# A change to a kernel

A Trainium2 kernel in raw Bass. Each change is traced through the code before it is run; then its result is given, and at the end why.

## The inputs

The reference program's inputs, by name, type and shape:

~~~text
L0_attn_a_x: float32 [8, 256, 128]
L0_attn_a_Wq: float32 [128, 128]
L0_attn_a_Wk: float32 [128, 128]
L0_attn_a_Wv: float32 [128, 128]
L0_attn_a_Wo: float32 [128, 128]
L0_attn_b_w_qkv: float32 [128, 3072]
L0_attn_b_w_out: float32 [1024, 128]
L0_ffn_gate_w: float32 [8, 128]
L0_ffn_gate_b: float32 [8]
L0_ffn_w1: float32 [8, 256, 128]
L0_ffn_b1: float32 [8, 256]
L0_ffn_w3: float32 [8, 256, 128]
L0_ffn_b3: float32 [8, 256]
L0_ffn_w2: float32 [8, 128, 128]
L0_ffn_b2: float32 [8, 128]
L0_ffn_sw1: float32 [256, 128]
L0_ffn_sb1: float32 [256]
L0_ffn_sw3: float32 [256, 128]
L0_ffn_sb3: float32 [256]
L0_ffn_sw2: float32 [128, 128]
L0_ffn_sb2: float32 [128]
L1_attn_a_W_Q: float32 [128, 128]
L1_attn_a_W_K: float32 [128, 128]
L1_attn_a_W_V: float32 [128, 128]
L1_attn_a_W_O: float32 [128, 128]
L1_attn_b_W_up: float32 [128, 256]
L1_attn_b_b_up: float32 [256]
L1_attn_b_conv_w: float32 [128, 3]
L1_attn_b_conv_b: float32 [128]
L1_attn_b_W_delta: float32 [128, 128]
L1_attn_b_b_delta: float32 [128]
L1_attn_b_W_B: float32 [128, 64]
L1_attn_b_b_B: float32 [64]
L1_attn_b_W_C: float32 [128, 64]
L1_attn_b_b_C: float32 [64]
L1_attn_b_A_log: float32 [128, 64]
L1_attn_b_D_skip: float32 [128]
L1_attn_b_W_down: float32 [128, 128]
L1_attn_b_b_down: float32 [128]
L1_ffn_gate_w: float32 [32, 128]
L1_ffn_w_gate_up: float32 [32, 128, 128]
L1_ffn_w_down: float32 [32, 64, 128]
L1_ffn_shared_w_gate_up: float32 [128, 128]
L1_ffn_shared_w_down: float32 [64, 128]
~~~

## The kernel

This version passes the check below. Parts that the changes do not touch are left out, as marked.

~~~python
from contextlib import ExitStack
import concourse.bass as bass
from concourse import mybir
LAYERS = 8
PASSES = 4
ALU = mybir.AluOpType
ACT = mybir.ActivationFunctionType
AX_X = mybir.AxisListType.X
F32 = mybir.dt.float32
BF16 = mybir.dt.bfloat16
F32R = mybir.dt.float32r
P = 128
T = 512
NT = T // P
L = 256
NB = T // L
H = 16
DA = 8
DB = 64
E0, K0 = 8, 2
E1, K1 = 32, 4
# ... lines 22 to 27 left out
    for name, width in parts:
# ... lines 29 to 50 left out
def up_tables():
    return [layout([(f"{w}{e}", P) for e in range(E0 + 1) for w in ("w1g", "w3g", "w1l", "w3l")]),
            layout([(f"{w}{p}", P) for p in range(E1 // 2) for w in ("g", "u")])]
class Core:
    def __init__(self, nc, ctx, const_in, half_in, weights_in, up_in):
        self.nc, self.ctx = nc, ctx
        self.const_in, self.half_in, self.weights_in, self.up_in = const_in, half_in, weights_in, up_in
        self.const_at, self.half_at, self.group_at = tables()
        sb = self.sb
        self.const = sb("const", [P, self.const_at[1]])
        self.half = sb("half", [P, self.half_at[1]], BF16)
        self.weights = {g: sb(f"weights{g}", [P, self.group_at[g][1]]) for g in (3, 4, 5)}
        self.up_at = up_tables()
        self.up_high, self.up_low, self.up_whole = {}, {}, {}
# ... lines 65 to 69 left out
        self.base = sb("base", [P, 2, E1])
        self.banks = ctx.enter_context(nc.psum_tensor("banks", [P, 8, 512], F32))
        self.bank = [self.banks[:, i, :] for i in range(8)]
        self.tokens = [ctx.enter_context(nc.semaphore(f"tokens{p}")) for p in range(PASSES)]
        self.half_loaded = ctx.enter_context(nc.semaphore("half_loaded"))
        self.loaded_first = ctx.enter_context(nc.semaphore("loaded_first"))
        self.loaded = ctx.enter_context(nc.semaphore("loaded"))
        self.w_loaded = [ctx.enter_context(nc.semaphore(f"w_loaded{g}")) for g in range(6)]
        self.up_loaded = [ctx.enter_context(nc.semaphore(f"up_loaded{n}")) for n in range(2)]
# ... lines 79 to 82 left out
    def sb(self, name, shape, dt=F32):
        return self.ctx.enter_context(self.nc.sbuf_tensor(name, shape, dt, side="left"))
    def hold_weights(self, ctx, groups):
        for g in groups:
            self.weights[g] = ctx.enter_context(
                self.nc.sbuf_tensor(f"weights{g}", [P, self.group_at[g][1]], F32, side="left"))
    def hold_up(self, ctx, n):
# ... lines 90 to 95 stand in the diff
    def room(self, number):
        home, side = ExitStack(), ("right", "left")[number % 2]
        def sb(name, shape, dt=F32):
            return home.enter_context(self.nc.sbuf_tensor(f"{name}_{number}", shape, dt, side=side))
        return home, sb
    def table(self, act, name):
        if self.table_set != name:
            act.preload_act_table_set(name)
            self.table_set = name
    def load_tables(self, sp):
        rest = self.const_at[0]["cosq"][0]
        sp.dma_start(self.weights[0][:], self.weights_in[0]).then_inc(self.w_loaded[0], 16)
        sp.dma_start(self.const[:, rest:], self.const_in[:, rest:]).then_inc(self.loaded, 16)
        sp.dma_start(self.up_whole[0][:], self.up_in[0]).then_inc(self.up_loaded[0], 16)
        sp.dma_start(self.half[:], self.half_in).then_inc(self.half_loaded, 16)
        for g in range(1, 6):
            sp.dma_start(self.weights[g][:], self.weights_in[g]).then_inc(self.w_loaded[g], 16)
    def c(self, name):
        at, width = self.const_at[0][name]
        return self.const[:, at:at + width]
    def h(self, name):
        at, width = self.half_at[0][name]
        return self.half[:, at:at + width]
    def w(self, g, name):
        at, width = self.group_at[g][0][name]
        return self.weights[g][:, at:at + width]
    def up_parts(self, n, name):
        at, width = self.up_at[n][0][name]
        return self.up_high[n][:, at:at + width], self.up_low[n][:, at:at + width]
    def semaphores(self, layer, names):
        self.generations.pop(0).close()
        self.generations.append(self.ctx.enter_context(ExitStack()))
        self.opened += 1
        return {n: self.generations[-1].enter_context(self.nc.semaphore(f"{layer}{self.opened}_{n}")) for n in names}
# ... lines 130 to 146 left out
        def link(ins):
            self.count += 1
            ins.then_inc(self.sem, 1)
            engine.wait_ge(self.sem, self.count)
        return link
class Following:
    def __init__(self, piece, engine, nxt, host):
        self.piece, self.engine, self.done = piece, engine, 0
        self.count = nxt.pieces if nxt else 0
        self.upto = nxt.within[host] if nxt else []
    def slot(self, n):
        while self.done < self.count and self.done < self.upto[n]:
            self.piece(self.engine, 0, self.done)
            self.done += 1
    def rest(self):
# ... lines 162 to 171 left out
def keep_clock(k, pe, n, bank=5):
    for _ in range(n):
        pe.matmul(k.bank[bank][:], k.h("identb"), k.half[:, 0:512], start=True, stop=True)
def turn_in(k, x_in, nxt):
# ... lines 176 to 178 left out
    with ExitStack() as ctx:
        tok = ctx.enter_context(nc.sbuf_tensor("tok_in", [P, PASSES, NT, P], F32, side="left"))
        block = ctx.enter_context(nc.Block(no_gpsimd_drain=True))
# ... lines 182 to 226 left out
def turn_out(k, x_out):
    nc = k.nc
    s = k.semaphores("turn_out", ["turned", "copied", "stored"])
    with ExitStack() as ctx:
        tok = ctx.enter_context(nc.sbuf_tensor("tok_out", [P, PASSES, NT, P], F32, side="left"))
        block = ctx.enter_context(nc.Block(no_gpsimd_drain=True))
# ... lines 233 to 255 left out
PREP = ["n_cent", "n_sq", "n_copy", "n_var", "n_ln", "n_rstd", "n_out", "x_high", "x_low"]
# ... lines 257 to 263 left out
def prepare_scalar(k, act, s, p, n):
    if n == 0:
# ... lines 266 to 269 left out
        act.activation(k.xc[:], k.bank[7][:], ACT.Copy).then_inc(s["n_copy"], 1)
    if n == 1:
        act.wait_ge(s["n_var"], p + 1)
        k.table(act, "natural_log_exp_and_others")
        act.activation(k.sq[:], k.bank[7][:], ACT.Ln, bias=k.c("eps")).then_inc(s["n_ln"], 1)
        act.wait_ge(s["n_ln"], p + 1)
        act.activation(k.sq[:], k.sq[:], ACT.Exp, scale=-0.5).then_inc(s["n_rstd"], 1)
def prepare_gpsimd(k, pool, s, p):
    pool.wait_ge(s["n_rstd"], p + 1)
    pool.tensor_tensor(k.xn[:, p % 2, :], k.xc[:], k.sq[:], ALU.mult).then_inc(s["n_out"], 1)
def cut_scalar(k, act, s, p, x_high):
    act.wait_ge(s["n_out"], p + 1)
    act.activation(x_high[:, p % 2, :], k.xn[:, p % 2, :], ACT.Copy).then_inc(s["x_high"], 1)
# ... lines 283 to 286 left out
ROUTE = ["logits", "r_diff", "r_exp", "r_mask", "r_count", "r_split", "r_turned", "r_rows"]
# ... lines 288 to 302 left out
def route_turn(k, pe, s, p, split):
    pe.wait_ge(s["r_split"], p + 1)
    rows = split.shape[2]
# ... lines 306 to 312 left out
def route_vector(k, dve, s, link, buf, p, n, experts, choices, bias, seg, cap):
    E = experts
# ... lines 315 to 319 left out
    cw = buf["cw"][:, :, 0:E]
    W = buf["cw"].shape[2]
# ... lines 322 to 361 left out
        link(dve.tensor_copy(part(0), buf["cw"][:]))
        link(dve.tensor_tensor(buf["rest"][:], buf["cw"][:], part(0), ALU.subtract))
        link(dve.tensor_copy(part(1), buf["rest"][:]))
        link(dve.tensor_tensor(buf["rest"][:], buf["rest"][:], part(1), ALU.subtract))
        dve.tensor_copy(part(2), buf["rest"][:]).then_inc(s["r_split"], 1)
    if n == 5:
        dve.wait_ge(s["r_turned"], p + 1)
        rows = 3 * W
        dve.tensor_copy(buf["rows"][0:rows, p % 2, :], k.bank[7][:].bitcast(BF16)[0:rows, 0:T]) \
# ... lines 371 to 376 left out
    buf["cw"], buf["rest"] = sb("r_cw", [P, NT, width]), sb("r_rest", [P, NT, width])
    buf["split"] = sb("r_split", [P, NT, 3 * width], BF16)
    buf["rows"] = sb("r_rows", [P, 2, T], BF16)
# ... lines 380 to 382 left out
def linear_attention(k, number):
    nc = k.nc
    G, N = 0, DA
    ALL = PASSES * N
    width, step = k.up_at[0][1], 4 * P
    cuts = [slice(at, at + step) for at in range(0, width, step)]
# ... lines 389 to 391 left out
    links = Chain(s["links"])
    home, sb = k.room(number)
    q, qn, kk = sb("lin_q", [P, T]), sb("lin_qn", [P, 2, T]), sb("lin_k", [P, 2, T])
    q_low, k_low = sb("lin_q_low", [P, T]), sb("lin_k_low", [P, T])
    ksum, prod, inv = sb("lin_ksum", [P, T]), sb("lin_prod", [P, T]), sb("lin_inv", [P, T])
# ... lines 397 to 421 left out
        link = links.on(act)
# ... lines 423 to 437 left out
    def gpsimd(pool, p, n):
        if n == 1:
            prepare_gpsimd(k, pool, s, p)
        if n == 4:
            pool.wait_ge(s["ksum"], p + 1)
            pool.tensor_tensor(prod[:], ksum[:], q[:], ALU.mult).then_inc(s["prod"], 1)
        if n == 6:
            pool.wait_ge(s["inv"], p + 1)
            pool.tensor_tensor(qn[:, p % 2, :], q[:], inv[:], ALU.mult).then_inc(s["qn"], 1)
# ... lines 447 to 473 left out
    def programs(nxt, block, kv, state, weighted):
# ... lines 475 to 521 left out
        def _(pool):
            follow = Following(nxt.gpsimd, pool, nxt, "lin")
            for g in range(ALL):
# ... lines 525 to 536 left out
                if e in (2, 5, 7) and p < 3:
                    i = 3 * p + (2, 5, 7).index(e)
                    pool.wait_ge(s["up_high"], i + 1)
                    pool.tensor_tensor(k.up_low[0][:, cuts[i]], k.up_whole[0][:, cuts[i]],
                                       k.up_high[0][:, cuts[i]].bitcast(F32), ALU.subtract).then_inc(s["up_low"], 1)
            follow.rest()
        @block.vector
        def _(dve):
            follow = Following(nxt.vector, dve, nxt, "lin")
            def residual(p):
                dve.wait_ge(s["y"], N * (p + 1))
                dve.tensor_tensor(k.x[:, p, :], k.x[:, p, :], k.bank[6][:], ALU.add).then_inc(s["done"], 1)
            for g in range(ALL):
                p, e = g // N, g % N
                dve.wait_ge(s["v"], g + 1)
                dve.tensor_tensor(kv[:, g % 2, :], k.bank[g % 2][:], kk[:, p % 2, :], ALU.mult).then_inc(s["kv"], 1)
# ... lines 553 to 566 left out
def biased_ffn(k, number):
    nc = k.nc
    G, N, W = 1, E0 + 1, E0 + 1
    CW = (4, 6)
    ALL = PASSES * N
    s = k.semaphores("ffn0", ["dve", "h", "cw", "h1", "h3", "gate", "linear", "tanh", "act", "down",
                              "cw_turned", "cw_rows", "summed", "done"] + PREP + ROUTE)
    w = lambda name: k.w(G, name)
    links = Chain(s["dve"])
    home, sb = k.room(number)
# ... lines 577 to 579 left out
    def tensor(pe, p, n):
        if n == 0:
            if p == 0:
                pe.wait_ge(k.loaded, 16)
                pe.wait_ge(k.half_loaded, 16)
                pe.wait_ge(k.w_loaded[G], 16)
# ... lines 586 to 599 left out
    def scalar(act, p, n):
# ... lines 601 to 608 left out
        if n == 8:
            act.wait_ge(s["cw_turned"], p + 1)
            act.activation(cwr[0:W, p % 2, :], k.bank[7][0:W, :], ACT.Copy).then_inc(s["cw_rows"], 1)
    def gpsimd(pool, p, n):
        if n == 2:
            prepare_gpsimd(k, pool, s, p)
    def vector(dve, p, n):
        link = links.on(dve)
        if n == 0 and p == 0:
            dve.wait_ge(k.w_loaded[G], 16)
# ... lines 619 to 626 left out
    def run(nxt):
        s1 = [sb(f"ffn0_s1{c}", [P, 2, T]) for c in "gl"]
        hg, hl = sb("ffn0_hg", [P, 2, T]), sb("ffn0_hl", [P, 2, T])
        th = sb("ffn0_th", [P, 2, T])
        p1 = sb("ffn0_p1", [P, T])
# ... lines 632 to 634 left out
    def programs(nxt, block, s1, hg, hl, th, p1, a):
# ... lines 636 to 639 left out
        def _(pe):
# ... lines 641 to 657 left out
            def spread_weights(g):
# ... lines 659 to 663 left out
                pe.matmul(k.bank[CW[g % 2]][:], k.h("sel0")[0:3 * W, e * P:(e + 1) * P], buf["rows"][0:3 * W, p % 2, :],
                          start=True, stop=True).then_inc(s["cw"], 1)
            def down(g):
                p, e = g // N, g % N
                pe.wait_ge(s["act"], g + 1)
                if e == 0 and p >= 1:
                    pe.wait_ge(s["done"], p)
                pe.matmul(k.bank[5][:], w(f"w2{e}"), a[:, g % 2, :], start=(e == 0), stop=False) \
                    .then_inc(s["down"], 1)
                if e == N - 1:
                    pe.wait_ge(s["cw_rows"], p + 1)
                    pe.matmul(k.bank[5][:], w("b2")[0:W, :], cwr[0:W, p % 2, :], start=False, stop=True) \
                        .then_inc(s["summed"], 1)
# ... lines 677 to 690 left out
        def _(act):
            follow = Following(nxt.scalar, act, nxt, "ffn0")
            act.wait_ge(k.w_loaded[G], 16)
            k.table(act, "exp_and_others")
            def first(g, c):
# ... lines 696 to 699 left out
                act.activation(s1[c][:, g % 2, :], k.bank[2 * c][:], ACT.Identity,
                               bias=w("b1" + "gl"[c])[:, e:e + 1]).then_inc(s["h1"], 1)
            first(0, 0)
            first(0, 1)
            for g in range(ALL):
# ... lines 705 to 707 left out
                act.wait_ge(s["gate"], g + 1)
                if g >= 2:
                    act.wait_ge(s["act"], g - 1)
                act.activation(th[:, g % 2, :], hg[:, g % 2, :], ACT.Tanh, scale=ALPHA / 2).then_inc(s["tanh"], 1)
# ... lines 712 to 719 left out
        def _(pool):
            follow = Following(nxt.gpsimd, pool, nxt, "ffn0")
            for g in range(ALL):
                pool.wait_ge(s["h3"], 2 * g + 1)
                pool.tensor_scalar(hg[:, g % 2, :], hg[:, g % 2, :], LIMIT, -BIG, ALU.min, ALU.max) \
                    .then_inc(s["gate"], 1)
# ... lines 726 to 734 left out
        def _(dve):
            link = links.on(dve)
            follow = Following(nxt.vector, dve, nxt, "ffn0")
            def hidden(g):
                e = g % N
                for c, h in enumerate((hg, hl)):
                    dve.wait_ge(s["h1"], 2 * g + c + 1)
                    dve.wait_ge(s["h"], 4 * g + 2 * c + 2)
                    dve.scalar_tensor_tensor(h[:, g % 2, :], k.bank[2 * c + 1][:], w("b3" + "gl"[c])[:, e:e + 1],
                                             s1[c][:, g % 2, :], ALU.add, ALU.mult).then_inc(s["h3"], 1)
            def residual(p):
                dve.wait_ge(s["summed"], p + 1)
                dve.tensor_tensor(k.x[:, p, :], k.x[:, p, :], k.bank[5][:], ALU.add).then_inc(s["done"], 1)
            hidden(0)
            hidden(1)
            for g in range(ALL):
                dve.wait_ge(s["tanh"], g + 1)
                link(dve.scalar_tensor_tensor(p1[:], th[:, g % 2, :], 1.0, hg[:, g % 2, :], ALU.add, ALU.mult))
                dve.wait_ge(s["linear"], g + 1)
                link(dve.scalar_tensor_tensor(p1[:], hl[:, g % 2, :], 1.0, p1[:], ALU.add, ALU.mult))
                if g + 2 < ALL:
                    hidden(g + 2)
                dve.wait_ge(s["cw"], g + 1)
                if g >= 2:
                    dve.wait_ge(s["down"], g - 1)
                dve.tensor_tensor(a[:, g % 2, :], p1[:], k.bank[CW[g % 2]][:], ALU.mult).then_inc(s["act"], 1)
                dve.wait_ge(s["act"], g + 1)
                if g >= N and g % N == 0:
                    residual(g // N - 1)
                if g // N + 1 < PASSES:
                    vector(dve, g // N + 1, g % N)
                else:
                    follow.slot(g % N)
            residual(PASSES - 1)
            follow.rest()
    return Stage(s, home, N, {"lin": (1, 2, 3, 4, 5, 6, 7, 9), "wide": (0,) * 7 + (1, 3, 3, 3, 4, 4, 5, 7, 8)},
                 tensor, scalar, gpsimd, vector, run, prepared)
def rotary_attention(k, number):
    nc = k.nc
    G = 3
    NS = 4 * 2 * NB
    ALL = PASSES * NS
    RING, DEEP = 3, 3
# ... lines 778 to 784 stand in the diff
    table = lambda name: spread(k.c(name), [P, NB, L], 1)
    two = lambda ap: ap.rearrange("p (b t) -> p b t", b=NB)
    home, sb = k.room(number)
    vm = sb("rot_v_by_head", [P, 2, NT, H, 4 * DA])
    q, kk, km = sb("rot_q", [P, 2, T]), sb("rot_k", [P, T]), sb("rot_km", [P, 2, 4, T])
    t1, t2 = sb("rot_t1", [P, T]), sb("rot_t2", [P, T])
    def tensor(pe, p, n):
        if n == 6:
            if p == 0:
                pe.wait_ge(k.loaded, 16)
                pe.wait_ge(k.w_loaded[G], 16)
            if p >= 1:
                pe.wait_ge(s["vm"], p)
            if p >= 2:
                pe.wait_ge(s["done"], p - 1)
# ... lines 800 to 829 left out
    def gpsimd(pool, p, n):
        if n == 5 and p == 0:
            pool.memset(vm[:], 0.0).then_inc(s["cleared"], 1)
        if n == 8:
            prepare_gpsimd(k, pool, s, p)
        if n == 10:
            pool.wait_ge(s["roped"], 4 * p + 2)
            pool.tensor_tensor(q[:, p % 2, :], t1[:], t2[:], ALU.add).then_inc(s["q"], 1)
        if n == 12:
            pool.wait_ge(s["roped"], 4 * p + 4)
            pool.tensor_tensor(kk[:], t1[:], t2[:], ALU.add).then_inc(s["k"], 1)
            pool.wait_ge(s["k"], p + 1)
            for c in range(4):
                pool.tensor_scalar(km[:, p % 2, c, :], kk[:], k.c("rows")[:, c:c + 1], 1.0, ALU.mult, ALU.mult) \
                    .then_inc(s["km"], 1)
    def vector(dve, p, n):
        if 9 <= n < 13:
# ... lines 847 to 852 left out
            dve.tensor_tensor(two((t1, t2)[c % 2][:]), two(k.bank[7]), table(("cosq", "sinq", "cosk", "sink")[c]),
                              ALU.mult).then_inc(s["roped"], 1)
    def run(nxt):
        pin = sb("rot_pin", [P, RING, 2, 3 * P])
        pt = sb("rot_pt", [P, 2, 2, 3 * P])
        low = sb("rot_low", [P, RING, 2, 2])
        den, inv = sb("rot_den", [P, 2, NT, H]), sb("rot_inv", [P, NT, H])
        wide = sb("rot_wide", [P, NT, H, DA])
        shares, ot = sb("rot_shares", [P, T]), sb("rot_ot", [P, T])
# ... lines 862 to 864 left out
    def programs(nxt, block, pin, pt, low, den, inv, wide, shares, ot):
# ... lines 866 to 870 left out
        def _(pe):
            follow = Following(nxt.tensor, pe, nxt, "rot")
            def ahead(p, n):
# ... lines 874 to 876 left out
                if n == 6:
                    pe.wait_ge(s["vm"], PASSES)
                    pe.wait_ge(s["done"], PASSES - 1)
# ... lines 880 to 908 left out
            def weigh(i):
# ... lines 910 to 912 left out
                if i % NS == 0 and p >= 1:
                    pe.wait_ge(s["ot"], p)
# ... lines 915 to 922 left out
            def turn_shares(p):
                pe.wait_ge(s["wide"], p + 1)
# ... lines 925 to 931 left out
                ins.then_inc(s["wide_t"], 1)
            def output(p):
                pe.wait_ge(s["ot"], p + 1)
                pe.wait_ge(s["shares"], p + 1)
                pe.matmul(k.bank[7][:], w("wo"), ot[:], start=True, stop=True).then_inc(s["y"], 1)
            for i in range(ALL + DEEP):
                p, slot = i // NS, i % NS
# ... lines 939 to 944 left out
                if i < ALL:
                    ahead(p + 1, slot)
# ... lines 947 to 951 left out
            keep_clock(k, pe, WARM["residual"], bank=3)
        @block.scalar
        def _(act):
            follow = Following(nxt.scalar, act, nxt, "rot")
            def shared(p):
                act.wait_ge(s["wide_t"], p + 1)
                act.activation(shares[:], k.bank[7][:], ACT.Copy).then_inc(s["shares"], 1)
            for i in range(ALL):
                p, b, c, jj = stage(i)
                act.wait_ge(s["max"], i + 1)
                if i >= RING:
                    act.wait_ge(s["turned"], i - RING + 1)
                if i % NS == 0 and p >= 2:
                    act.wait_ge(s["inv"], p - 1)
                for m in range(2):
                    for t in range(2):
                        head = 4 * (2 * jj + m) + c
                        ins = act.activation(pin[:, i % RING, m, tiles[t]], k.bank[2 * (i % 2) + m][:, tiles[t]], ACT.Exp,
                                             bias=low[:, i % RING, t, m:m + 1],
# ... lines 971 to 975 left out
                    scalar(act, p + 1, i % NS)
                else:
                    follow.slot(i % NS)
            follow.rest()
            shared(PASSES - 1)
        @block.gpsimd
# ... lines 982 to 987 stand in the diff
            for p in range(PASSES):
                if p >= 1:
                    for n in range(NS):
                        gpsimd(pool, p, n)
                if p >= 1:
                    widen(p - 1)
                for i in (2 * p, 2 * p + 1):
                    cols = cuts[i]
                    pool.tensor_copy(k.up_high[1][:, cols], k.up_whole[1][:, cols]).then_inc(s["up_high"], 1)
# ... lines 997 to 1002 stand in the diff
        def _(dve):
            follow = Following(nxt.vector, dve, nxt, "rot")
            def ahead(p, n):
                if p < PASSES:
                    vector(dve, p, n)
                else:
                    follow.slot(n)
            def invert(p):
                dve.wait_ge(s["probs"], NS * (p + 1))
                if p >= 1:
                    dve.wait_ge(s["wide"], p)
                dve.reciprocal(inv[:], den[:, p % 2]).then_inc(s["inv"], 1)
            def normalise(p):
                dve.wait_ge(s["pv"], NS * (p + 1))
                dve.wait_ge(s["shares"], p + 1)
                if p >= 1:
                    dve.wait_ge(s["y"], p)
                dve.tensor_tensor(ot[:], k.bank[6][:], shares[:], ALU.mult).then_inc(s["ot"], 1)
            def residual(p):
                dve.wait_ge(s["y"], p + 1)
                dve.tensor_tensor(k.x[:, p, :], k.x[:, p, :], k.bank[7][:], ALU.add).then_inc(s["done"], 1)
            for i in range(ALL + DEEP):
                p, slot = i // NS, i % NS
                if p >= 1 and slot == DEEP and i < ALL:
                    normalise(p - 1)
                if p >= 1 and slot == 5:
                    residual(p - 1)
# ... lines 1030 to 1051 left out
def wide_attention(k, number):
    nc = k.nc
    G, HP = 2, H // 2
    NS = HP * NB
    ALL = PASSES * NS
    RING = 3
    s = k.semaphores("wide", ["proj", "moved", "v", "v_in", "scores", "max", "probs", "rden", "scaled", "turned",
                              "pt", "pv", "ot", "y", "done"] + PREP)
    at, _ = k.group_at[G][0]["wqkv"]
    wcol = lambda n: k.weights[G][:, at + n * P:at + (n + 1) * P]
    pair_of = lambda i: (i // NS, i % NS // NB, i % NB)
    home, sb = k.room(number)
# ... lines 1064 to 1094 left out
    def move(act, n):
# ... lines 1096 to 1099 left out
        act.activation(part[:, r, :], k.bank[7][:], ACT.Copy,
                       scale=float(DB) ** -0.5 if n % 2 == 0 else 1.0).then_inc(s["moved"], 1)
# ... lines 1102 to 1108 left out
    def tensor(pe, p, n):
        if n == 0:
            pe.wait_ge(k.w_loaded[G], 16)
# ... lines 1112 to 1123 left out
    def gpsimd(pool, p, n):
        if n == 2:
            prepare_gpsimd(k, pool, s, 0)
# ... lines 1127 to 1129 left out
    def run(nxt):
        pin = sb("wide_pin", [P, RING, 2, T])
        pt = sb("wide_pt", [P, 2, 2, T])
        low, den, rden = sb("wide_low", [P, RING, 4]), sb("wide_den", [P, RING, 4]), sb("wide_rden", [P, RING, 4])
        ot = sb("wide_ot", [P, HP, T])
        with nc.Block(no_gpsimd_drain=True) as block:
            programs(nxt, block, pin, pt, low, den, rden, ot)
    def programs(nxt, block, pin, pt, low, den, rden, ot):
# ... lines 1138 to 1141 left out
        def _(pe):
            follow = Following(nxt.tensor, pe, nxt, "wide")
# ... lines 1144 to 1148 left out
            def scores(i):
# ... lines 1150 to 1154 left out
                for t in range(2):
                    for m in range(2):
                        rows = slice(64 * m, 64 * m + 64)
# ... lines 1158 to 1171 left out
            def weigh(i):
# ... lines 1173 to 1175 left out
                if b == 0 and i >= 2:
                    pe.wait_ge(s["ot"], i // 2)
                if i % NS == 0 and p >= 1:
                    pe.wait_ge(s["done"], p)
# ... lines 1180 to 1184 left out
            def output(p):
                pe.wait_ge(s["ot"], HP * (p + 1))
# ... lines 1187 to 1224 left out
        def _(act):
            follow = Following(nxt.scalar, act, nxt, "wide")
            move(act, 2)
            for i in range(ALL + 2):
# ... lines 1229 to 1231 left out
                if i < ALL:
                    act.wait_ge(s["max"], i + 1)
                    if i >= RING:
                        act.wait_ge(s["turned"], i - RING + 1)
                    for m in range(2):
                        for t in range(2):
                            cols, n = slice(t * L, (t + 1) * L), 2 * m + t
                            ins = act.activation(pin[:, i % RING, m, cols], k.bank[2 * (i % 2) + m][:, cols], ACT.Exp,
                                                 bias=low[:, i % RING, n:n + 1],
# ... lines 1241 to 1248 left out
                if i >= 2 and i % 2 == 1:
# ... lines 1250 to 1253 left out
                    act.activation(ot[:, pair % HP, :], k.bank[6][:], ACT.Copy).then_inc(s["ot"], 1)
# ... lines 1255 to 1271 left out
        def _(dve):
            follow = Following(nxt.vector, dve, nxt, "wide")
            def residual(p):
                dve.wait_ge(s["y"], p + 1)
                dve.tensor_tensor(k.x[:, p, :], k.x[:, p, :], k.bank[6][:], ALU.add).then_inc(s["done"], 1)
            def invert(i):
                dve.wait_ge(s["probs"], i + 1)
                dve.reciprocal(rden[:, i % RING, :], den[:, i % RING, :]).then_inc(s["rden"], 1)
            for i in range(ALL + 2):
# ... lines 1281 to 1289 left out
                if i < ALL:
                    dve.wait_ge(s["scores"], i + 1)
                    dve.tensor_reduce(low[:, i % RING, :],
# ... lines 1293 to 1298 left out
                if p == PASSES - 1:
                    follow.slot(at_slot)
                if i >= NS + 2 and (i - 2) % NS == 0 and i < ALL + 2:
                    residual(p - 1)
            residual(PASSES - 1)
            follow.rest()
    return Stage(s, home, 9, {"ffn0": (1, 2, 3, 4, 5, 6, 7, 8, 9)}, tensor, scalar, gpsimd, vector, run)
def capped_ffn(k, number):
# ... lines 1307 to 1315 stand in the diff
    home, sb = k.room(number)
    buf = route_buffers(sb, E1, E1, k.base[:, number // 7, :])
    x_high, x_low = sb("ffn1_x_high", [P, 2, T], F32R), sb("ffn1_x_low", [P, 2, T], F32R)
    def tensor(pe, p, n):
        if n == 0:
            if p == 0:
                pe.wait_ge(k.w_loaded[G], 16)
# ... lines 1323 to 1327 left out
        if n == 5:
            route_logits(k, pe, s, p, G, E1)
        if n == 10:
            route_counts(k, pe, s, p, E1, buf["mask"])
# ... lines 1332 to 1342 left out
    def gpsimd(pool, p, n):
        if n == 3:
            prepare_gpsimd(k, pool, s, p)
    def vector(dve, p, n):
        link = links.on(dve)
        if n == 4:
            cut_vector(k, dve, s, p, x_high, x_low)
        if n in (5, 6, 7, 8, 11, 13):
# ... lines 1351 to 1361 stand in the diff
            if nxt and nxt.sync:
                nxt.sync(sp, 0)
        @block.tensor
        def _(pe):
            follow = Following(nxt and nxt.tensor, pe, nxt, "ffn1")
            def ahead(p, n):
# ... lines 1368 to 1372 left out
                follow.slot(n)
# ... lines 1374 to 1389 left out
            def spread_weights(g):
                p, n = g // N, g % N
                c = p * (N - 1) + n - 1
                if n == 1:
                    pe.wait_ge(s["r_rows"], p + 1)
                if c >= 2:
                    pe.wait_ge(s["act"], g - 1 if n >= 3 else g - 2)
                pe.matmul(k.bank[CW[c % 2]][:], k.h("sel1")[0:3 * E1, (n - 1) * P:n * P],
# ... lines 1398 to 1409 stand in the diff
            up(3)
            for g in range(ALL):
                if 1 <= g < ALL - 3:
                    up(g + 3)
# ... lines 1414 to 1446 stand in the diff
            follow = Following(nxt and nxt.vector, dve, nxt, "ffn1")
            def hidden(g):
                rows = slice(0, rows_of(g % N))
                i, o = g % 2, p1[:, g % RING, :]
                dve.wait_ge(s["tanh"], g + 1)
                dve.scalar_tensor_tensor(o[rows], th[rows, i, :], 1.0, k.bank[i][rows, :], ALU.add, ALU.mult) \
                    .then_inc(s["g_read"], 1)
                dve.wait_ge(s["g_read"], g + 1)
                dve.wait_ge(s["u"], g + 1)
                dve.tensor_tensor(o[rows], o[rows], k.bank[2 + i][rows, :], ALU.mult).then_inc(s["u_read"], 1)
            def weigh(g):
                p, n = g // N, g % N
# ... lines 1459 to 1465 stand in the diff
                else:
                    dve.wait_ge(s["cw"], c + 1)
                    dve.tensor_tensor(a[:, g % 2, :], o, k.bank[CW[c % 2]][:], ALU.mult).then_inc(s["act"], 1)
            def residual(p):
                dve.wait_ge(s["down"], (p + 1) * N)
                dve.tensor_tensor(k.x[:, p, :], k.x[:, p, :], k.bank[5][:], ALU.add).then_inc(s["done"], 1)
            hidden(0)
            hidden(1)
            weigh(0)
            hidden(2)
            hidden(3)
# ... lines 1477 to 1486 stand in the diff
                    follow.slot(g % N)
            residual(PASSES - 1)
            follow.rest()
    return Stage(s, home, N, {"rot": (0,) * 6 + (1, 3, 5, 7, 8, 10, 11, 12, 14, 17),
                              "ssm": (0,) * 8 + tuple(min(N, n // 3 + 1) for n in range(56))},
                 tensor, scalar, gpsimd, vector, run, prepared)
def state_space(k, number):
# ... lines 1494 to 1497 left out
    ALL = PASSES * NP
    s = k.semaphores("ssm", ["left", "left_in", "right", "right_in", "tanh_r", "conv", "tanh_c", "x", "delta", "z", "e", "u",
                             "ln", "b", "b_in", "c", "c_in", "gate", "ready", "rest", "split", "packed0", "packed1", "packed2", "packed3",
                             "bc", "a", "da", "dbx", "h", "hc", "red", "gated", "down", "dve", "acts", "resets", "done"] + PREP)
    w = lambda name: k.w(G, name)
    links, acts = Chain(s["dve"]), Chain(s["acts"])
# ... lines 1504 to 1513 stand in the diff
    def spot(i):
        return i % NP // 16, i % 16
    def sync(sp, p):
        sp.wait_ge(s["split"], 6 * (p + 1))
        if p >= 2:
            sp.wait_ge(s["bc"], 2 * NP * (p - 1))
# ... lines 1520 to 1523 left out
    def tensor(pe, p, n):
        if n == 7:
            if p == 0:
                pe.wait_ge(k.half_loaded, 16)
                pe.wait_ge(k.w_loaded[G], 16)
            if p >= 1:
                pe.wait_ge(s["c_in"], p)
            if p >= 2:
                pe.wait_ge(s["done"], p - 1)
# ... lines 1533 to 1535 left out
        if n == 15:
            pe.wait_ge(s["n_out"], p + 1)
            pe.matmul(k.bank[7][:], w("left"), k.xn[:, p % 2, :], start=True, stop=True).then_inc(s["left"], 1)
        if n == 17:
            pe.wait_ge(s["left_in"], p + 1)
            pe.matmul(k.bank[7][:], w("right"), k.xn[:, p % 2, :], start=True, stop=True).then_inc(s["right"], 1)
        if n == 27:
            pe.wait_ge(s["x"], p + 1)
            pe.wait_ge(s["right_in"], p + 1)
            pe.matmul(k.bank[7][:], w("delta"), xs[:, p % 2, :], start=True, stop=True).then_inc(s["delta"], 1)
        if n == 30:
            pe.wait_ge(s["z"], p + 1)
            pe.matmul(k.bank[7][:], w("wb"), xs[:, p % 2, :], start=True, stop=True).then_inc(s["b"], 1)
        if n == 33:
            pe.wait_ge(s["b_in"], p + 1)
            pe.matmul(k.bank[7][:], w("wc"), xs[:, p % 2, :], start=True, stop=True).then_inc(s["c"], 1)
    def scalar(act, p, n):
        link = acts.on(act)
        if n == 0 and p == 0:
            act.wait_ge(k.w_loaded[G], 16)
        if n == 7:
            prepare_scalar(k, act, s, p, 0)
        if n == 11:
            prepare_scalar(k, act, s, p, 1)
        if n == 16:
            act.wait_ge(s["left"], p + 1)
            act.activation(left[:, :, 2:L + 2], two(k.bank[7]), ACT.Identity, bias=w("b_left")) \
# ... lines 1563 to 1575 stand in the diff
            act.activation(z[:], k.bank[7][:], ACT.Identity, bias=w("b_delta")).then_inc(s["z"], 1)
        if n == 29:
            act.wait_ge(s["z"], p + 1)
            act.wait_ge(s["x"], p + 1)
            link(act.activation(e[:], z[:], ACT.Abs))
            act.activation(e[:], e[:], ACT.Exp, scale=-1.0).then_inc(s["e"], 1)
        if n == 31:
            act.wait_ge(s["b"], p + 1)
            act.activation(bm[:, p % 2, :], k.bank[7][:], ACT.Identity, bias=w("b_b")).then_inc(s["b_in"], 1)
        if n == 34:
            act.wait_ge(s["c"], p + 1)
            act.activation(cm[:, p % 2, :], k.bank[7][:], ACT.Identity, bias=w("b_c")).then_inc(s["c_in"], 1)
# ... lines 1588 to 1590 left out
        if n in (39, 40):
# ... lines 1592 to 1596 left out
            act.activation(parts[:, v, 0, :], (delta, dx)[v][:], ACT.Copy).then_inc(s["split"], 1)
        if n in (43, 44, 47, 48):
            part, v = (n - 39) // 4, (n - 39) % 4
            act.wait_ge(s["rest"], 4 * p + 2 * (part - 1) + v + 1)
            act.activation(parts[:, v, part, :], rest[:, v, :], ACT.Copy).then_inc(s["split"], 1)
    def gpsimd(pool, p, n):
        if n == 12:
            prepare_gpsimd(k, pool, s, p)
        if n in (41, 42, 45, 46):
            part, v = (n - 41) // 4, (n - 41) % 2
            whole = (delta, dx)[v][:] if part == 0 else rest[:, v, :]
            pool.wait_ge(s["split"], 6 * p + 2 * part + v + 1)
            pool.tensor_tensor(rest[:, v, :], whole, parts[:, v, part, :], ALU.subtract).then_inc(s["rest"], 1)
    taps = w("conv_w")
    def vector(dve, p, n):
        link = links.on(dve)
        if n == 0 and p == 0:
            dve.wait_ge(k.w_loaded[G], 16)
            link(dve.memset(left[:, :, 0:2], 0.0))
        if n == 17:
            dve.wait_ge(s["left_in"], p + 1)
            link(dve.tensor_scalar(two(conv[:]), left[:, :, 0:L], taps[:, 0:1], w("conv_b"), ALU.mult, ALU.add))
        if n == 18:
            link(dve.scalar_tensor_tensor(two(conv[:]), left[:, :, 1:L + 1], taps[:, 1:2], two(conv[:]),
                                          ALU.mult, ALU.add))
        if n == 19:
            dve.scalar_tensor_tensor(two(conv[:]), left[:, :, 2:L + 2], taps[:, 2:3], two(conv[:]),
# ... lines 1624 to 1635 stand in the diff
            dve.tensor_scalar(u[:], e[:], 1.0, None, ALU.add).then_inc(s["u"], 1)
        if n == 32:
            dve.wait_ge(s["u"], p + 1)
            link(dve.scalar_tensor_tensor(fix[:], u[:], 1.0, e[:], ALU.subtract, ALU.subtract))
        if n == 36:
            dve.wait_ge(s["ln"], p + 1)
            link(dve.tensor_tensor(fix[:], ln[:], fix[:], ALU.subtract))
        if n == 37:
            dve.scalar_tensor_tensor(delta[:], z[:], 0.0, fix[:], ALU.max, ALU.add).then_inc(s["ready"], 1)
        if n == 38:
            dve.wait_ge(s["ready"], 2 * p + 1)
            dve.tensor_tensor(dx[:], delta[:], xs[:, p % 2, :], ALU.mult).then_inc(s["ready"], 1)
    def run(nxt):
# ... lines 1649 to 1651 left out
        with nc.Block(no_gpsimd_drain=True) as block:
            programs(nxt, block, y, gated, dbx, h, hc)
    def programs(nxt, block, y, gated, dbx, h, hc):
# ... lines 1655 to 1660 left out
        def _(pe):
# ... lines 1662 to 1682 left out
            def project(p):
# ... lines 1684 to 1688 left out
                pe.matmul(k.bank[7][:], w("down"), gated[:], start=True, stop=True).then_inc(s["down"], 1)
            pe.wait_ge(s["resets"], 1)
            for i in range(ALL + HOLD):
# ... lines 1692 to 1699 left out
                elif i < ALL:
                    if i % NP == 8:
                        pe.wait_ge(s["done"], PASSES - 1)
# ... lines 1703 to 1707 left out
        def _(act):
# ... lines 1709 to 1711 left out
            for i in range(ALL):
                act.wait_ge(s["bc"], 2 * i + 1)
                spot_i = two(k.bank[DELTA[i % AHEAD]])[:, :, 1:]
                act.activation(spot_i, spot_i, ACT.Exp, scale=k.a_neg[:, i % NP:i % NP + 1]).then_inc(s["da"], 1)
# ... lines 1716 to 1737 left out
        def _(dve):
# ... lines 1739 to 1741 left out
            dve.tensor_scalar(k.a_neg[:], k.a_neg[:], -1.0, None, ALU.mult).then_inc(s["a"], 1)
# ... lines 1743 to 1751 left out
            def residual(p):
                dve.wait_ge(s["down"], p + 1)
                dve.scalar_tensor_tensor(k.x[:, p, :], k.bank[7][:], w("b_down"), k.x[:, p, :], ALU.add, ALU.add) \
                    .then_inc(s["done"], 1)
            for i in range(ALL + 1):
                if i < ALL:
# ... lines 1758 to 1762 left out
                    dve.tensor_tensor(dbx[:, i % AHEAD, :], k.bank[DELTA_X[i % AHEAD]][:], bm[:, i // NP % 2, :], ALU.mult) \
                        .then_inc(s["dbx"], 1)
                if i >= 1:
# ... lines 1766 to 1770 left out
                    dve.tensor_tensor_scan(h[:, n % HOLD, :], k.bank[DELTA[n % AHEAD]][:], dbx[:, n % AHEAD, :], 0.0,
                                           ALU.mult, ALU.add).then_inc(s["h"], 1)
                if i < ALL:
                    if i >= NP and i % NP == HOLD - 1:
                        finish(i // NP - 1)
                    if i >= NP and i % NP == HOLD + 2:
                        residual(i // NP - 1)
                    if i < ALL - NP:
                        vector(dve, i // NP + 1, i % NP)
                    else:
                        follow.slot(i % NP)
            follow.rest()
            finish(PASSES - 1)
            residual(PASSES - 1)
    return Stage(s, home, NP, {"ffn1": (8, 12, 13, 17, 19, 20, 23, 26, 29, 32, 36, 39, 41, 43, 45, 47, NP)},
                 tensor, scalar, gpsimd, vector, run, sync=sync)
def hybrid_kernel(nc, x_in, const_in, half_in, weights_in, up_in, x_out):
    with ExitStack() as ctx:
        k = Core(nc, ctx, const_in, half_in, weights_in, up_in)
        first, second = ExitStack(), ExitStack()
        k.hold_weights(first, (0, 1, 2))
        k.hold_up(first, 0)
        k.s_in = k.semaphores("turn_in", ["turned", "copied"])
        present = PLAN[0](k, 0)
        k.hold_whole(present.home, 0, "right")
        turn_in(k, x_in, present)
        for n in range(LAYERS):
# ... lines 1798 to 1803 stand in the diff
            present = following
        second.close()
        turn_out(k, x_out)
PLAN = [linear_attention, biased_ffn, wide_attention, biased_ffn,
        rotary_attention, capped_ffn, state_space, capped_ffn]
def kernel(**inputs):
# ... lines 1810 to 1812 left out
    const_at, half_at, group_at = tables()
# ... lines 1814 to 1817 left out
    def put(packed, where, name, a, rows=slice(0, P)):
        at, width = where[name]
        packed[rows, at:at + width] = a
# ... lines 1821 to 1830 left out
    scale = 1.0 / np.sqrt(np.float64(DA))
    cos, sin = np.cos(angle.astype(np.float64)), np.sin(angle.astype(np.float64)) * sign
    put(const, const_at[0], "cosq", cos * scale)
    put(const, const_at[0], "sinq", sin * scale)
# ... lines 1835 to 1872 left out
    def lay_up(n, name, a):
        at, width = up_tables()[n][0][name]
        ups[n][:, at:at + width] = a
    def lay(g, name, a):
        at, width = group_at[g][0][name]
# ... lines 1878 to 1945 left out
~~~

## The check

Each version is built for the chip and then run in the instruction-level simulator with its race detector on. The run must end, and the outputs must be finite and agree with the reference within bounds. A version can fail by a data race, a semaphore race, a deadlock, NaN or inf, wrong values, a read of memory that it has not written, or a refusal by the build. The simulator fills memory that was never written with NaN and refuses most reads of bytes that still belong to an earlier tile.

## Change 1, to the kernel above

~~~diff
--- before.py
+++ after.py
@@ -90,6 +90,10 @@
         width = self.up_at[n][1]
         self.up_high[n] = ctx.enter_context(self.nc.sbuf_tensor(f"up_high{n}", [P, width], F32R, side="left"))
         self.up_low[n] = ctx.enter_context(self.nc.sbuf_tensor(f"up_low{n}", [P, width], F32R, side="left"))
+    def hold_down(self, ctx):
+        width = E1 // 2 * P
+        self.down_high = ctx.enter_context(self.nc.sbuf_tensor("down_high", [P, width], F32R, side="left"))
+        self.down_low = ctx.enter_context(self.nc.sbuf_tensor("down_low", [P, width], F32R, side="left"))
     def hold_whole(self, ctx, n, side):
         self.up_whole[n] = ctx.enter_context(
             self.nc.sbuf_tensor(f"up_whole{n}", [P, self.up_at[n][1]], F32, side=side))
@@ -778,7 +782,8 @@
     width, step = k.up_at[1][1], 4 * P
     cuts = [slice(at, at + step) for at in range(0, width, step)]
     s = k.semaphores("rot", ["proj", "roped", "q", "k", "km", "vm", "cleared", "scores", "max", "probs", "turned", "pt", "pv",
-                             "links", "inv", "wide", "wide_t", "shares", "ot", "y", "done", "up_high", "up_low"] + PREP)
+                             "links", "inv", "wide", "wide_t", "shares", "ot", "y", "done", "up_high", "up_low", "down_high",
+                             "down_low"] + PREP)
     w = lambda name: k.w(G, name)
     stage = lambda i: (i // NS, i % NS // 8, i % 8 // 2, i % 2)
     tiles = (slice(0, P), slice(P, 3 * P))
@@ -982,6 +987,8 @@
         def _(pool):
             follow = Following(nxt.gpsimd, pool, nxt, "rot")
             pool.wait_ge(k.up_loaded[1], 16)
+            pool.wait_ge(k.w_loaded[4], 16)
+            down_at, _ = k.group_at[4][0]["d0"]
             def widen(p):
                 pool.wait_ge(s["inv"], p + 1)
                 pool.tensor_copy(wide[:], spread(inv[:], [P, NT, H, DA], 3)).then_inc(s["wide"], 1)
@@ -997,6 +1004,12 @@
                     pool.wait_ge(s["up_high"], i + 1)
                     pool.tensor_tensor(k.up_low[1][:, cols], k.up_whole[1][:, cols],
                                        k.up_high[1][:, cols].bitcast(F32), ALU.subtract).then_inc(s["up_low"], 1)
+                cols = cuts[p]
+                whole = k.weights[4][:, down_at + cols.start:down_at + cols.stop]
+                pool.tensor_copy(k.down_high[:, cols], whole).then_inc(s["down_high"], 1)
+                pool.wait_ge(s["down_high"], p + 1)
+                pool.tensor_tensor(k.down_low[:, cols], whole, k.down_high[:, cols].bitcast(F32), ALU.subtract) \
+                    .then_inc(s["down_low"], 1)
             follow.rest()
             widen(PASSES - 1)
         @block.vector
@@ -1307,9 +1320,10 @@
     nc = k.nc
     G, N = 4, E1 // 2 + 1
     CW = (4, 6)
-    RING = 5
+    RING, LAG = 5, 3
     ALL = PASSES * N
-    s = k.semaphores("ffn1", ["dve", "g", "u", "cw", "tanh", "g_read", "u_read", "act", "down", "done"] + PREP + ROUTE)
+    s = k.semaphores("ffn1", ["dve", "g", "u", "cw", "tanh", "g_read", "u_read", "act", "a_high", "a_low",
+                              "down", "done"] + PREP + ROUTE)
     w = lambda name: k.w(G, name)
     rows_of = lambda n: 64 if n == 0 else P
     links = Chain(s["dve"])
@@ -1351,11 +1365,14 @@
             route_vector(k, dve, s, link, buf, p, (5, 6, 7, 8, 11, 13).index(n), E1, K1, None, "seg1", True)
     def prepared(pe):
         pe.wait_ge(s["r_rows"], 1)
+    routed = lambda g: g // N * (N - 1) + max(0, g % N - 1)
+    step = lambda c: c // (N - 1) * N + c % (N - 1) + 1
     def run(nxt):
+        a_high, a_low = sb("ffn1_a_high", [P, LAG, T], F32R), sb("ffn1_a_low", [P, LAG, T], F32R)
         th, p1, a = sb("ffn1_th", [P, 2, T]), sb("ffn1_p1", [P, RING, T]), sb("ffn1_a", [P, 2, T])
         with nc.Block(no_gpsimd_drain=True) as block:
-            programs(nxt, block, th, p1, a)
-    def programs(nxt, block, th, p1, a):
+            programs(nxt, block, th, p1, a, a_high, a_low)
+    def programs(nxt, block, th, p1, a, a_high, a_low):
         @block.sync
         def _(sp):
             k.zero_stale(sp, s)
@@ -1398,12 +1415,21 @@
                           buf["rows"][0:3 * E1, p % 2, :], start=True, stop=True).then_inc(s["cw"], 1)
             def down(g):
                 p, n = g // N, g % N
-                pe.wait_ge(s["act"], g + 1)
                 if n == 0 and p >= 1:
                     pe.wait_ge(s["done"], p)
-                rows = rows_of(n)
-                pe.matmul(k.bank[5][:], w("sd" if n == 0 else f"d{n - 1}")[0:rows, :], a[0:rows, g % 2, :],
-                          start=(n == 0), stop=(n == N - 1)).then_inc(s["down"], 1)
+                if n == 0:
+                    pe.wait_ge(s["act"], g + 1)
+                    pe.matmul(k.bank[5][:], w("sd")[0:64, :], a[0:64, g % 2, :], start=True, stop=False) \
+                        .then_inc(s["down"], 1)
+                    return
+                c = routed(g)
+                high, low = k.down_high[:, (n - 1) * P:n * P], k.down_low[:, (n - 1) * P:n * P]
+                pe.wait_ge(s["a_high"], c + 1)
+                pe.matmul(k.bank[5][:], high, a_high[:, c % LAG, :], start=False, stop=False)
+                pe.matmul(k.bank[5][:], low, a_high[:, c % LAG, :], start=False, stop=False)
+                pe.wait_ge(s["a_low"], c + 1)
+                pe.matmul(k.bank[5][:], high, a_low[:, c % LAG, :], start=False, stop=(n == N - 1)) \
+                    .then_inc(s["down"], 1)
             up(0)
             up(1)
             up(2)
@@ -1414,33 +1440,56 @@
                 ahead(g // N + 1, g % N)
                 if g % N:
                     spread_weights(g)
-                if g >= 1:
-                    down(g - 1)
-            down(ALL - 1)
+                if g >= LAG:
+                    down(g - LAG)
+            for g in range(ALL - LAG, ALL):
+                down(g)
             follow.rest()
             keep_clock(k, pe, WARM["residual"], bank=3)
         @block.scalar
         def _(act):
             follow = Following(nxt and nxt.scalar, act, nxt, "ffn1")
             k.table(act, "exp_and_others")
+            def cut_a(g):
+                if g % N == 0:
+                    return
+                c = routed(g)
+                act.wait_ge(s["act"], g + 1)
+                if c >= LAG:
+                    act.wait_ge(s["down"], step(c - LAG) + 1)
+                act.activation(a_high[:, c % LAG, :], a[:, g % 2, :], ACT.Copy).then_inc(s["a_high"], 1)
             for g in range(ALL):
                 rows, i = rows_of(g % N), g % 2
                 act.wait_ge(s["g"], g + 1)
                 if g >= 2:
                     act.wait_ge(s["g_read"], g - 1)
                 act.activation(th[0:rows, i, :], k.bank[i][0:rows, :], ACT.Tanh, scale=0.5).then_inc(s["tanh"], 1)
+                if g >= 5:
+                    cut_a(g - 5)
                 if g >= 3 and (g - 3) // N + 1 < PASSES:
                     scalar(act, (g - 3) // N + 1, (g - 3) % N)
                 elif g >= 3:
                     follow.slot((g - 3) % N)
                 k.table(act, "exp_and_others")
+            for g in range(ALL - 5, ALL):
+                cut_a(g)
             follow.rest()
             k.table(act, "natural_log_exp_and_others")
         @block.gpsimd
         def _(pool):
             follow = Following(nxt and nxt.gpsimd, pool, nxt, "ffn1")
-            for p in range(1, PASSES):
-                prepare_gpsimd(k, pool, s, p)
+            for g in range(ALL):
+                c = routed(g)
+                if g // N + 1 < PASSES:
+                    gpsimd(pool, g // N + 1, g % N + 2)
+                else:
+                    follow.slot(g % N)
+                if g % N:
+                    pool.wait_ge(s["a_high"], c + 1)
+                    if c >= LAG:
+                        pool.wait_ge(s["down"], step(c - LAG) + 1)
+                    pool.tensor_tensor(a_low[:, c % LAG, :], a[:, g % 2, :], a_high[:, c % LAG, :].bitcast(F32),
+                                       ALU.subtract).then_inc(s["a_low"], 1)
             follow.rest()
         @block.vector
         def _(dve):
@@ -1459,7 +1508,9 @@
                 c = p * (N - 1) + n - 1
                 o = p1[:, g % RING, :]
                 dve.wait_ge(s["u_read"], g + 1)
-                if g >= 2:
+                if g >= 2 and (g - 2) % N:
+                    dve.wait_ge(s["a_low"], routed(g - 2) + 1)
+                elif g >= 2:
                     dve.wait_ge(s["down"], g - 1)
                 if n == 0:
                     dve.tensor_scalar(a[0:64, g % 2, :], o[0:64], 0.5, None, ALU.mult).then_inc(s["act"], 1)
@@ -1477,10 +1528,10 @@
             for g in range(ALL):
                 if 1 <= g < ALL - 3:
                     hidden(g + 3)
+                if g >= N and g % N == LAG - 1:
+                    residual(g // N - 1)
                 if g:
                     weigh(g)
-                if g >= N and g % N == 0:
-                    residual(g // N - 1)
                 if g // N + 1 < PASSES:
                     vector(dve, g // N + 1, g % N)
                 else:
@@ -1504,10 +1555,12 @@
     home, sb = k.room(number)
     two = lambda ap: ap.rearrange("p (b t) -> p b t", b=NB)
     left = sb("ssm_left", [P, NB, L + 2])
-    right, gate = sb("ssm_right", [P, T]), sb("ssm_gate", [P, 2, T])
-    conv, tc, xs = sb("ssm_conv", [P, T]), sb("ssm_tc", [P, T]), sb("ssm_xs", [P, 2, T])
+    rest = sb("ssm_rest", [P, 2, T])
+    right, tc = rest[:, 0, :], rest[:, 1, :]
+    gate = sb("ssm_gate", [P, 2, T])
+    conv, xs = sb("ssm_conv", [P, T]), sb("ssm_xs", [P, 2, T])
     z, e, u, ln, fix = (sb(f"ssm_{name}", [P, T]) for name in ("z", "e", "u", "ln", "fix"))
-    delta, dx, rest = sb("ssm_delta", [P, T]), sb("ssm_dx", [P, T]), sb("ssm_rest", [P, 2, T])
+    delta, dx = sb("ssm_delta", [P, T]), sb("ssm_dx", [P, T])
     parts = sb("ssm_parts", [P, 2, 3, T], BF16)
     packed = sb("ssm_packed", [P, 2, 2, 4, T], BF16)
     bm, cm = sb("ssm_bm", [P, 2, T]), sb("ssm_cm", [P, 2, T])
@@ -1563,13 +1616,13 @@
                 .then_inc(s["left_in"], 1)
         if n == 18:
             act.wait_ge(s["right"], p + 1)
-            act.activation(right[:], k.bank[7][:], ACT.Identity, bias=w("b_right")).then_inc(s["right_in"], 1)
+            act.activation(right, k.bank[7][:], ACT.Identity, bias=w("b_right")).then_inc(s["right_in"], 1)
         if n == 21:
             k.table(act, "exp_and_others")
             act.wait_ge(s["right_in"], p + 1)
-            act.activation(gate[:, p % 2, :], right[:], ACT.Tanh, scale=0.5).then_inc(s["tanh_r"], 1)
+            act.activation(gate[:, p % 2, :], right, ACT.Tanh, scale=0.5).then_inc(s["tanh_r"], 1)
             act.wait_ge(s["conv"], p + 1)
-            act.activation(tc[:], conv[:], ACT.Tanh, scale=0.5).then_inc(s["tanh_c"], 1)
+            act.activation(tc, conv[:], ACT.Tanh, scale=0.5).then_inc(s["tanh_c"], 1)
             k.table(act, "natural_log_exp_and_others")
         if n == 28:
             act.wait_ge(s["delta"], p + 1)
@@ -1624,12 +1677,12 @@
                                      ALU.mult, ALU.add).then_inc(s["conv"], 1)
         if n == 23:
             dve.wait_ge(s["tanh_c"], p + 1)
-            link(dve.scalar_tensor_tensor(conv[:], tc[:], 1.0, conv[:], ALU.add, ALU.mult))
+            link(dve.scalar_tensor_tensor(conv[:], tc, 1.0, conv[:], ALU.add, ALU.mult))
         if n == 24:
             dve.tensor_scalar(xs[:, p % 2, :], conv[:], 0.5, None, ALU.mult).then_inc(s["x"], 1)
         if n == 25:
             dve.wait_ge(s["tanh_r"], p + 1)
-            dve.scalar_tensor_tensor(gate[:, p % 2, :], gate[:, p % 2, :], 1.0, right[:], ALU.add, ALU.mult) \
+            dve.scalar_tensor_tensor(gate[:, p % 2, :], gate[:, p % 2, :], 1.0, right, ALU.add, ALU.mult) \
                 .then_inc(s["gate"], 1)
         if n == 31:
             dve.wait_ge(s["e"], p + 1)
@@ -1798,6 +1851,7 @@
             if n == 4:
                 first.close()
                 k.hold_up(second, 1)
+                k.hold_down(second)
             following = PLAN[n + 1](k, n + 1) if n + 1 < LAYERS else None
             present.run(following)
             present.home.close()
~~~

### Trace

1. The hunks, in order.
- `hold_down`: new F32R tensors `down_high`, `down_low`, [128, 2048], left side.
- rot semaphores: adds `down_high`, `down_low`.
- rot gpsimd: waits on `w_loaded[4]`, takes `down_at`.
- rot gpsimd loop: cuts `weights[4]` into `down_high`/`down_low` at `cuts[p]`.
- ffn1: `LAG = 3`, semaphores `a_high`, `a_low`.
- ffn1: `routed`, `step`, buffers `a_high`, `a_low` [128, 3, 512] F32R.
- `down`: three matmuls into bank 5 for n ≥ 1.
- PE loop: `down(g - LAG)`; ACT gains `cut_a`; Pool loop rewritten.
- `weigh`: waits on `a_low` or `down`.
- DVE loop: `residual` moves to `g % N == 2`, before `weigh(g)`.
- ssm: `right`, `tc` become `rest[:, 0, :]`, `rest[:, 1, :]`; three hunks drop `[:]`.
- `hybrid_kernel`: `hold_down(second)` at n == 4.

2. The weight cut. `cuts[p]` for p = 0..3 covers columns 0..2047, matching 16 × 128. The subtract follows `pool.wait_ge(s["down_high"], p + 1)`, so the Pool read-after-write is closed. The first read is in layer 5, a later block. Whether d0..d15 lie contiguously from `down_at` is decided in left-out lines. F32R outputs from Pool and ACT have legal SBUF operands, and the new matmuls pair F32R with F32R.

3. Indices. N = 17, ALL = 68. `routed(1) = 0`, `routed(16) = 15`, `routed(18) = 16`, `routed(67) = 63`. `step(0) = 1`, `step(16) = 18`, `step(63) = 67`: the inverse. `down` still increments once per g, so `residual` waiting for `(p + 1) * N` holds. `a_high` and `a_low` reach 64. Slot reuse at c = 3 (g = 4) waits `down >= step(0) + 1 = 2`, which is `down(1)`, the reader of slot 0. The increment sits on the last of three matmuls, and the Trainium skill's "TensorE: Matmul & The Clock Gate" states that matmuls start and end in program order, so it covers all three.

4. Reuse of `a`. `weigh(g)` waits `a_low >= routed(g-2) + 1`; that subtract read `a` and waited for `a_high`, so both readers are done. For g = 19, g − 2 = 17 has n = 0 and the wait is `down >= 18`, the direct reader. For g = 18, `a_low >= 16` is from g = 16. Closed.

5. Does the main pipeline cycle? PE iteration j: `up(j+3)`, ahead, `spread_weights(j)`, `down(j-3)`. DVE iteration j: `hidden(j+3)`, `weigh(j)`. ACT iteration j: tanh(j), `cut_a(j-5)`, `scalar` slot j−3.
- `weigh(g)` needs `cut_a(g-2)`, after tanh(g+3), which needs `up(g+3)` at PE iteration g and `g_read` of `hidden(g+1)`.
- `up(g+3)` follows `down(g-4)`, needing `cut_a(g-4)` at ACT iteration g+1. Earlier.
- `cut_a(g-2)` waits on `down(g-5)` (or g−6), PE iteration g−2. Earlier.
- tanh(g+4) follows `cut_a(g-2)`, needing `weigh(g-2)`; `hidden(g+4)` is DVE iteration g+1. Earlier.
- Start: `hidden(3)` needs tanh(3), free of cuts; `weigh(1)` has no wait; `weigh(2)` waits `down >= 1`.

6. That last wait. `down(0)` is issued at PE iteration 3, after `up(6)` and `spread_weights(3)`. For g = 3: n = 3, c = 2, so `pe.wait_ge(s["act"], g - 1 if n >= 3 else g - 2)` asks `act >= 2`: `weigh(0)` and `weigh(1)`. That is met without `weigh(2)`. `up(6)` reuses banks of g = 4; its waits are left out, and `hidden(4)` runs at DVE iteration 1, before `weigh(2)`. DVE iteration 2 runs `hidden(5)` first, needing `up(5)` and tanh(5), both reachable. So `down(0)` issues and `weigh(2)` proceeds, unless `ahead(1, 3)` blocks.

7. The pass boundary. `weigh(19)` waits `down >= 18`; `down(17)` is at PE iteration 20 after `spread_weights(20)`, which needs `act >= 19`, `weigh(18)`. `down(17)` waits `done >= 1`. `residual(0)` now runs at DVE iteration 19 before `weigh(19)` and needs `down >= 17`: `down(16)` at PE iteration 19, after `spread_weights(19)` (n = 2, `act >= 17`) and `up(22)` (`hidden(20)`, DVE iteration 17). `down(16)` needs `cut_a(16)` after tanh(21). `hidden(22)` needs tanh(22), after `cut_a(16)` whose `down(13)` is long done. No cycle; bank 5 is read before `start=True` overwrites it.

8. The preparation slots. `gpsimd(pool, p+1, g % N + 2)` reaches `n == 3` at g % N = 1, once per pass for p = 1..3, before the subtract of g = 1. It waits `n_rstd`, from an ACT slot m run at iteration m+3; the slot lines are left out. The printed `n == 3` and `cut_vector` at `n == 4` bound it early. `a_low(1)` is first needed by `weigh(3)` and `down(1)` at PE iteration 4, after `ahead(1, 4)`.
- DVE slot 4 needs `x_high` from an ACT slot; PE slot 5, `route_logits`, follows it.
- An ACT slot 3 or 4 runs at iteration 6 or 7, after `cut_a(1)` or `cut_a(2)`, needing `weigh(2)` at most. tanh(7) needs `up(7)` at PE iteration 4. Reachable.
- PE slots 0..3 precede `down(0)`. A PE slot m ≤ 3 needing ACT slot m−1 needs ACT iteration m+2 ≤ 5: tanh(5) and `cut_a(0)`, which returns. Reachable.
- Later slots: PE `ahead` at j precedes `down(j-3)`; `weigh(j)` needs `a_low(j-2)`, whose wait is `down(j-5)`. DVE slots below j stay free.
`follow.slot` on Pool in the last pass adds waits on ssm pieces; with table value `n // 3 + 1`, piece 12 runs at slot 5, needing ACT piece 11 at slot 4, ACT iteration 58, after `cut_a(53)`. Pool slot 5 is g = 56, so `a_low(53)` is done. No cycle shows.

9. The ssm alias, within a pass. `rest[:, 0, :]` is `right`, read by ACT at n = 21 and DVE at n = 25. Pool writes it at n = 41 after `split >= 6p + 1`. The waits at n = 39, 40 are left out, but those copies read `delta` and `dx`, produced under `ready` at DVE n = 37, 38. The DVE `link` at n = 36 and the `u` wait follow n = 25 on that queue; n = 25 itself increments `gate` with no printed wait. The ordering rests on a later DVE completion implying the earlier read, plausible for an in-order queue (the skill's "PSUM — Partial Sum Buffer" calls the VectorE and ScalarE queues strict FIFO), but it is a risk. `tc` read at n = 23 is under `link`. Closed.

10. The alias, across passes. ACT n = 18 of pass p+1 writes `right`. The last reads of `rest` are ACT n = 47, 48 of pass p, which waited on Pool's `rest` counts, so Pool's writes are ordered. The write-after-read is on one engine; between them stand links at n = 11 (`n_ln` wait) and waits on `da`-dependent work. `act.wait_ge(s["n_ln"], p + 1)` follows a later ACT completion. This holds on the same in-order basis.

11. Space. Left grows by 2 × 8192 bytes; each ffn1 room grows by 2 × 6144; ssm shrinks by 4096. ffn1 rooms are numbers 5 and 7, left side. The total cannot be formed from the printed lines; the 28 KiB growth remains an open risk. `run` allocates in room 5 after room 6 exists on the right, and `hold_down` precedes room 5, so stack order is kept.

12. Weighing. No printed cycle, count mismatch or unwritten read was found. The dropped low × low term is tiny. Open risks: SBUF space at build, the aliased `right` read at n = 25, and unseen slots. The riskiest new access is Pool's write of `rest[:, 0, :]`, closed by `pool.wait_ge(s["split"], 6 * p + 2 * part + v + 1)` through the `ready` chain. The forecast is a pass.

Verdict before the run: it passes the check (chance of passing: 62 in 100).

### Result

The version passed the check. It also gave the right result on a Trainium2 chip.

## Why change 1 passed

A near version failed with a data race:

~~~text
RaceCondition: Single-core race (core 0)
WRITE(ffn1_a_high_5) without proper synchronization with prior op READ(ffn1_a_high_5) which is PE instruction #4345, but this WRITE is only synchronized with PE instructions through #4343.
Prior Instruction I-12761 :  PE Matmult out=[dt.float32@banks_set+2560:[[4096, 128], [1, 512]]] in=[dt.float32r@ffn1_a_high_5_set:[[1536, 128], [1, 512]], dt.float32r@down_low_set+1152:[[2048, 128], [1, 128]]] start_tensor_calc=False stop_tensor_calc=False tile_size=(128, 128) tile_position=(0, 0) 
[cut]
~~~

From that version to this one:

~~~diff
--- before.py
+++ after.py
@@ -1367,4 +1367,5 @@
         pe.wait_ge(s["r_rows"], 1)
     routed = lambda g: g // N * (N - 1) + max(0, g % N - 1)
+    step = lambda c: c // (N - 1) * N + c % (N - 1) + 1
     def run(nxt):
         a_high, a_low = sb("ffn1_a_high", [P, LAG, T], F32R), sb("ffn1_a_low", [P, LAG, T], F32R)
@@ -1455,6 +1456,6 @@
                 c = routed(g)
                 act.wait_ge(s["act"], g + 1)
-                if g > LAG:
-                    act.wait_ge(s["down"], g - LAG)
+                if c >= LAG:
+                    act.wait_ge(s["down"], step(c - LAG) + 1)
                 act.activation(a_high[:, c % LAG, :], a[:, g % 2, :], ACT.Copy).then_inc(s["a_high"], 1)
             for g in range(ALL):
@@ -1486,6 +1487,6 @@
                 if g % N:
                     pool.wait_ge(s["a_high"], c + 1)
-                    if g > LAG:
-                        pool.wait_ge(s["down"], g - LAG)
+                    if c >= LAG:
+                        pool.wait_ge(s["down"], step(c - LAG) + 1)
                     pool.tensor_tensor(a_low[:, c % LAG, :], a[:, g % 2, :], a_high[:, c % LAG, :].bitcast(F32),
                                        ALU.subtract).then_inc(s["a_low"], 1)
~~~

The weak place is the three-slot ring `a_high[:, c % LAG, :]`: `cut_a` overwrites the slot that `down` read three routed steps earlier. The rule comes from the code. `down` increments once per g, so the reader of c − 3 has finished only at `step(c - LAG) + 1`. The Trainium skill ("TensorE: Matmul & The Clock Gate") states that matmuls end in program order, so that increment covers all three.

The near version waited for `g - LAG`, one short inside a pass. Most trips hid this, because `cut_a(g)` follows tanh(g+5), whose `up(g+5)` is issued after the reader. The last `up` is `up(67)` at PE iteration 64, ahead of `down(61)`.

The message fits that spot. `banks_set+2560` is bank 5, and `down_low_set+1152` gives n = 10. With slot 0, c is 9 or 57, and only 57 (g = 61) lacks the cover. The writer is likely `cut_a(64)`, c = 60. It waited for `down >= 61`, which stops at `down(60)`. Its `act` wait reaches `spread_weights(64)`, likely #4343, two before #4345.

`act.wait_ge(s["down"], step(c - LAG) + 1)` now asks for 62. The Pool line gives `a_low` the same count; the message shown reports no race there.

The trace in hindsight. Step 3 decided it with the ring wait, but tested only c = 3; the wait first matters at c = 60, g = 64.

Step 1, "three hunks drop `[:]`": two hunks do, on five lines.

Step 5, "`weigh(1)` has no wait": it waits `u_read >= 2` and `cw >= 1`.

Step 8, "piece 12 runs at slot 5": the table is ssm's `"ffn1": (8, 12, 13, ...)`. Piece 12 runs at slot 2 (Pool g = 53), ACT piece 11 at slot 1, iteration 55, after `cut_a(50)`. Still no cycle.

Steps 2, 6, 7, 8 and 9 rested on left-out lines. The build settles the space doubt; the check showed no race on `rest` and no deadlock.

To carry over. When a ring is indexed by one counter (`c`) and its release semaphore counts another (`g`), convert the previous reader's index and add one. Test the last trips, where the look-ahead work that ordered the earlier trips has stopped.
